# A change to a kernel

A Trainium2 kernel in raw Bass for eight cores. Each change is traced through the code before it is run; then its result is given, and at the end why.

## The inputs

From the reference program:

~~~python
kernel_name = 'mk_hybrid_d1_jaxref_1024_8b525a'
~~~

The reference program's inputs, by name, type and shape, before any split over the cores:

~~~text
L0_attn_a_x: float32 [8, 2048, 1024]
L0_attn_a_w_q: float32 [1024, 1024]
L0_attn_a_w_k: float32 [1024, 1024]
L0_attn_a_w_v: float32 [1024, 1024]
L0_attn_a_w_o: float32 [1024, 1024]
L0_attn_b_Wq: float32 [1024, 1024]
L0_attn_b_Wk: float32 [1024, 1024]
L0_attn_b_Wv: float32 [1024, 1024]
L0_attn_b_Wo: float32 [1024, 1024]
L0_ffn_router_w: float32 [16, 1024]
L0_ffn_correction_bias: float32 [16]
L0_ffn_gate_w: float32 [16, 1024, 256]
L0_ffn_up_w: float32 [16, 1024, 256]
L0_ffn_down_w: float32 [16, 256, 1024]
L0_ffn_shared_gate_w: float32 [2048, 1024]
L0_ffn_shared_up_w: float32 [2048, 1024]
L0_ffn_shared_down_w: float32 [1024, 2048]
~~~

## The kernel

This version passes the check below. Parts that the changes do not touch are left out, as marked.

~~~python
import numpy as np
import ml_dtypes
import concourse.bass as bass
import concourse.mybir as mybir
from concourse.bass_utils import run_bass_kernel_spmd
F32 = mybir.dt.float32
BF16 = mybir.dt.bfloat16
AF = mybir.ActivationFunctionType
ALU = mybir.AluOpType
AX = mybir.AxisListType
BF = ml_dtypes.bfloat16
S = 2048
H = 1024
CC = 8
NH = 16
DH = 64
QCA = 512
NT = 16
NB = 80
RB = 5
SB = 16
UB = 16
NX = 5
NEB = 6
LAG = 3
SWAP = [i ^ 1 for i in range(32)]
NQA = 4
NE = 16
WINDOW = 256
ENGS = ("t", "v", "s", "g", "y")
ALL_STAGES = ("ln1", "attn_a", "ln2", "ffn1", "ln3", "attn_b", "ln4", "ffn2")
ORDER = [SB * (i % RB) + i // RB for i in range(NB)]
class Rec:
    def __init__(self, nc):
        self.nc = nc
        self.prog = {e: [] for e in ENGS}
        self.cnt = {}
        self.lastwait = {e: {} for e in ENGS}
        self.sems = {}
        self.owner = {}
        self.pw = [None] * 8
        self.pr = [[] for _ in range(8)]
    def sem(self, name, owner=None):
        self.cnt[name] = 0
        self.owner[name] = owner
    def tok(self, name):
        return (name, self.cnt[name])
    def op(self, eng, fn, waits=(), inc=None, n=1):
        lw = self.lastwait[eng]
        real = []
        for w in waits:
            if w is None:
                continue
            s_, v = w
            if v > 0 and lw.get(s_, 0) < v:
                real.append((s_, v))
                lw[s_] = v
        out_tok = None
        if inc is not None:
            self.cnt[inc] += n
            out_tok = (inc, self.cnt[inc])
        sems = self.sems
        def play(e, real=real, fn=fn, inc=inc, n=n):
            for s_, v in real:
                e.wait_ge(sems[s_], v)
            inst = fn(e)
            if inc is not None:
                if inst is None:
                    e.nop().then_inc(sems[inc], n)
                else:
                    inst.then_inc(sems[inc], n)
        self.prog[eng].append(play)
        return out_tok
    def dma(self, eng, out, in_, sem, waits=()):
        return self.op(eng, lambda e, o=out, i=in_: e.dma_start(out=o, in_=i),
                       waits=waits, inc=sem, n=16)
    def mmw(self, bank, fn, waits=(), start=True, stop=True, nowait=False, noinc=False):
        ws = list(waits)
        if start and not nowait:
            ws += self.pr[bank]
        do_inc = (stop and not noinc) or noinc == "force"
        tok = self.op("t", fn, ws, inc="mm" if do_inc else None)
        if start:
            self.pr[bank] = []
        if stop:
            self.pw[bank] = tok
        return tok
    def takepr(self, bank):
        r = self.pr[bank]
        self.pr[bank] = []
        return list(r)
    def twait(self, waits):
        self.op("t", lambda e: None, waits=waits)
    def prd(self, eng, bank, fn, waits=(), inc=None):
        inc = inc or {"v": "vec", "s": "act"}[eng]
        tok = self.op(eng, fn, list(waits) + [self.pw[bank]], inc=inc)
        self.pr[bank].append(tok)
        return tok
    def prd2(self, eng, banks, fn, waits=(), inc=None):
        inc = inc or {"v": "vec", "s": "act"}[eng]
        tok = self.op(eng, fn, list(waits) + [self.pw[b] for b in banks], inc=inc)
        for b in banks:
            self.pr[b].append(tok)
        return tok
def _blocked(wt):
    c, f = wt.shape
    return np.ascontiguousarray(
        wt.reshape(c // 128, 128, f // 128, 128).transpose(2, 1, 0, 3))
def host_prep(ins):
# ... lines 110 to 115 left out
    sgb = _blocked(np.ascontiguousarray(np.asarray(ins["L0_ffn_shared_gate_w"]).T))
# ... lines 117 to 131 left out
    d["cbias"] = np.ascontiguousarray(
        np.tile(np.asarray(ins["L0_ffn_correction_bias"]).astype(np.float32), (128, NE)))
# ... lines 134 to 160 left out
def build_nc(stages):
    nc = bass.Bass("TRN2", target_bir_lowering=False)
    ap = {}
    def din(name, shape, dtype=F32):
        ap[name] = nc.dram_tensor(name, list(shape), dtype, kind="ExternalInput").ap()
    AMATS = ("aq", "ak", "av", "ao", "bq", "bk", "bv", "bo")
# ... lines 167 to 179 left out
    yout = nc.dram_tensor("y", [NT, 128, H], F32, kind="ExternalOutput").ap()
    sc = {}
    sc["sgsu"] = nc.dram_tensor("sgsu_bf", [16, 128, 2048], BF16, kind="Internal").ap()
    sc["sd"] = nc.dram_tensor("sd_bf", [8, 128, 2048], BF16, kind="Internal").ap()
    sc["wex"] = nc.dram_tensor("wex_bf", [NE * 128, 6144], BF16, kind="Internal").ap()
    xr = nc.dram_tensor("xr", [S, H], BF16, kind="Internal").ap()
    ys = nc.dram_tensor("ys", [NB * 128, H], F32, kind="Internal").ap()
    sb = {}
    def sbt(name, shape, dtype, off=None):
        if off is None:
            sb[name] = nc.alloc_sbuf_tensor(name, list(shape), dtype)
        else:
            sb[name] = nc.alloc_sbuf_tensor_at(name, list(shape), dtype, offset=off)
        return sb[name]
# ... lines 194 to 210 left out
    RX = R4 + 24704
    RY = RX + 8192
    RZ = [RY + 8192]
    top = nc.sbuf_top
    ph_id = [0]
    def at(name, shape, dtype, off):
        nbytes = int(np.prod(shape[1:])) * (2 if dtype == BF16 else 4)
        assert off + nbytes <= top, f"SBUF overflow at {name}: {off + nbytes - top} over"
        return sbt(f"{name}_{ph_id[0]}", shape, dtype, off=off)
    def own(name, shape, dtype):
        o = RZ[0]
        nbytes = int(np.prod(shape[1:])) * (2 if dtype == BF16 else 4)
        RZ[0] += (nbytes + 31) // 32 * 32
        return at(name, shape, dtype, o)
# ... lines 225 to 235 left out
    PPf = [nc.alloc_psum_tensor(f"PP{i}", [128, 1024], F32) for i in range(4)]
    P = [PPf[i // 2][:, 512 * (i % 2):512 * (i % 2) + 512] for i in range(8)]
    k = Rec(nc)
    k.sem("mm", "t")
    k.sem("act", "s")
    k.sem("vec", "v")
    for s_ in ("dcst", "dcs", "dst", "dcb", "xr", "yst0", "yst1", "yst2"):
        k.sem(s_, "y")
    for i in range(NT):
        k.sem(f"dx{i}", "y")
    for i in range(8):
        k.sem(f"sy{i}", "y")
        k.sem(f"sg{i}", "g")
    for s_ in ["gcst", "fcs", "fce", "su0", "su1"] + [f"xst{i}" for i in range(NX)] + [f"wx{i}" for i in range(RB)] + [f"cg{i}" for i in range(6)]:
        k.sem(s_, "g")
    for m in range(3):
        for i in range(2):
            k.sem(f"aw{m}{i}", "g")
    for i in range(8):
        k.sem(f"wo{i}", "g")
    bound = {}
    cst_tok = [None]
    eps_tok = [None]
    rw_tok = [None]
    xt = [None] * NT
    def xcol(cc, t0, n):
        o = (t0 // 1024) * CC * 1024 + cc * 1024 + t0 % 1024
        return sb["xn"][:, o:o + n]
    def emit_load(pre):
        k.dma("y", sb["cbf_sb"][:], ap["cbf"], "dcst")
        k.dma("y", sb["msk_sb"][:], ap["msk"], "dcst")
        cst_tok[0] = k.dma("y", sb["cf_sb"][:], ap["cf"], "dcst")
        for t in range(NT):
            xt[t] = k.dma("y", sb["x"][:, t * H:(t + 1) * H], ap["xin"][t], f"dx{t}")
            if t == 7:
                k.dma("y", pre["cos"][:], ap["cos"], "dcs")
                pre["cs_tok"] = k.dma("y", pre["sin"][:], ap["sin"], "dcs")
        k.op("v", lambda e: e.memset(sb["ones_bf"][:], 1.0), inc="vec")
        eps_tok[0] = k.op("v", lambda e: e.memset(sb["eps_sb"][:], 1e-5), inc="vec")
    def cast_pieces():
        out = []
        for name, sem in (("sgsu", "fcs"), ("sd", "fcs"), ("wex", "fce")):
# ... lines 278 to 283 left out
            for r in range(0, src.shape[0], rows):
                out.append(lambda wait, d=dst[r:r + rows], s_=src[r:r + rows], sem=sem:
                           k.dma("g", d, s_, sem, waits=[wait]))
        return out
    class Norm:
        def __init__(self, rows):
            self.rows = rows
            self.tm = [None] * NT
            self.fm = [None] * NT
            self.agg = [None] * NT
            self.rst = [None] * 4
            self.last = [None] * NT
            self.nm = [None] * 4
        def stats(self, t):
            for h in range(2):
                s_ = k.op("v", lambda e, h=h: e.bn_stats(
                    sb["lnst"][:, t % 4 * 12 + 6 * h:t % 4 * 12 + 6 * h + 6],
                    sb["x"][:, t * H + 512 * h:t * H + 512 * h + 512]), waits=[xt[t]], inc="vec")
            self.agg[t] = k.op("v", lambda e: e.bn_aggr(
                sb["lnmv"][:, 2 * t:2 * t + 2], sb["lnst"][:, t % 4 * 12:t % 4 * 12 + 12]),
                waits=[s_], inc="vec")
        def rstd(self, g):
            r = sb["lnr"][:, 4 * g:4 * g + 4]
            mv3 = sb["lnmv"][:].rearrange("p (t c) -> p t c", c=2)
            a1 = k.op("s", lambda e: e.activation(
                r, mv3[:, 4 * g:4 * g + 4, 1], AF.Ln, bias=sb["eps_sb"][:, 0:1]),
                waits=[self.agg[4 * g + 3], eps_tok[0]], inc="act")
            self.rst[g] = k.op("s", lambda e: e.activation(r, r, AF.Exp, scale=-0.5),
                               waits=[a1], inc="act")
        def shift(self, g):
            mv3 = sb["lnmv"][:].rearrange("p (t c) -> p t c", c=2)
            self.nm[g] = k.op("v", lambda e: e.scalar_tensor_tensor(
                sb["lnm"][:, 4 * g:4 * g + 4], mv3[:, 4 * g:4 * g + 4, 0], -1.0,
                sb["lnr"][:, 4 * g:4 * g + 4], ALU.mult, ALU.mult), waits=[self.rst[g]], inc="vec")
        def norm_s(self, t):
            n = len(self.rows)
            self.tm[t] = k.op("s", lambda e: e.activation(
                self.rows[t % n], sb["x"][:, t * H:(t + 1) * H], AF.Identity,
                bias=sb["lnm"][:, t:t + 1], scale=sb["lnr"][:, t:t + 1]),
                waits=[self.nm[t // 4], xt[t], self.last[t - n] if t >= n else None], inc="act")
        def norm(self, t):
            n = len(self.rows)
            self.tm[t] = k.op("v", lambda e: e.tensor_scalar(
                self.rows[t % n], sb["x"][:, t * H:(t + 1) * H],
                sb["lnmv"][:, 2 * t:2 * t + 1], sb["lnr"][:, t:t + 1],
                ALU.subtract, ALU.mult),
                waits=[self.rst[t // 4], self.last[t - n] if t >= n else None], inc="vec")
        def keep(self, t):
            self.kept = k.dma("y", xr[t * 128:(t + 1) * 128], self.rows[t], "xr", waits=[self.tm[t]])
        def turn(self, t):
            bnk = 4 + t % 2
            pT = P[bnk].bitcast(BF16)
            src = self.rows[t % len(self.rows)]
            for cc in range(CC):
                self.last[t] = k.mmw(bnk, lambda e, cc=cc: e.transpose(
                    pT[:, cc * 128:cc * 128 + 128], src[:, cc * 128:cc * 128 + 128], ident),
                    waits=[self.tm[t], cst_tok[0]], start=(cc == 0), stop=(cc == CC - 1))
            fm = sb["xn"][:, (t // 8) * 8192:(t // 8) * 8192 + 8192].rearrange(
                "p (c s) -> p c s", c=CC)[:, :, (t % 8) * 128:(t % 8) * 128 + 128]
            self.fm[t] = k.prd("s", bnk, lambda e: e.copy(
                fm, pT.rearrange("p (c s) -> p c s", c=CC)))
    def attn_alloc(mode):
# ... lines 346 to 372 left out
        def loadw(m, c, wait=()):
            pre["wtok"][(m, c)] = k.dma("g", pre["w"][m][c % 2][:], ap[pre["mats"][m]][c],
                                        f"aw{m}{c % 2}", waits=[pre["wfree"].get((m, c - 2))] + list(wait))
        def loadwo(j, wait):
            pre["wtok"][(3, j)] = k.dma("g", pre["wo"][j], ap[pre["mats"][3]][j], f"wo{j}", waits=wait)
        pre["loadw"], pre["loadwo"] = loadw, loadwo
        return pre
    def emit_attn(pre, ln, lead, paced):
        a = pre["a"]
        Q, K, V, eb, em = pre["Q"], pre["K"], pre["V"], pre["eb"], pre["em"]
        aoT, aot, sq, rp = pre["aoT"], pre["aot"], pre["sq"], pre["rp"]
        wtok, wfree = pre["wtok"], pre["wfree"]
        blk2 = sb["cbf_sb"][:, 256:258]
        mask = sb["msk_sb"]
        identf = sb["cf_sb"][:, 128:256]
        sel = sb["cf_sb"][0:4, 256:512]
        one = sb["ones_bf"][:, 0:1]
        ones_tok = None
        for i in range(2):
            vv = V[i][:].rearrange("p (t c) -> p t c", c=65)[:, :, 64:65]
            ones_tok = k.op("v", lambda e, vv=vv: e.memset(vv, 1.0), inc="vec")
        entry = [k.tok("vec"), k.tok("act")]
        entry = [pre.get("early", entry)] + [entry] * 7
        pfree = {}
        pj = {"last": 6, "open": False, "short": 0}
        def bank():
            pj["short"] += 1
            if not pj["open"] and pj["short"] > 2:
                return 6 + pj["short"] % 2
            return 13 - pj["last"]
        def proj_bank():
            pj["last"], pj["open"], pj["short"] = 13 - pj["last"], True, 0
            return pj["last"]
        def mm(out, lhsT, rhs, waits=(), start=True, stop=True, inc=False):
            return k.op("t", lambda e: e.matmul(out, lhsT, rhs, start=start, stop=stop),
                        waits=waits, inc="mm" if inc else None)
        def vec(fn, waits):
            return k.op("v", fn, waits=waits, inc="vec")
        info = {c: {} for c in range(CC)}
        now = [None]
        vq = {}
        def follow(n, fn):
            if now[0] is None or n == 0:
                fn()
            else:
                vq.setdefault(now[0] + n, []).append(fn)
# ... lines 419 to 421 left out
        def proj_units(c, m, qc):
# ... lines 423 to 425 left out
            def part(lo):
                def go():
# ... lines 428 to 451 left out
                        def turn():
                            st["t"] = vec(lambda e: e.tensor_mul(
                                rp[1][:], rp[1][:], pre["sin"][:, q0:q0 + QCA]), [t2])
                        def join():
                            info[c][(m, qc)] = rp_tok[0] = vec(lambda e: e.tensor_add(
                                dst, rp[0][:], rp[1][:]), [t1, st["t"], old])
                        follow(1, turn)
                        follow(2, join)
                    else:
                        info[c][(m, qc)] = k.op("s", lambda e: e.copy(dst, P[bnk]),
                                                waits=[tk, old] + entry[c], inc="act")
                        pfree[bnk] = [info[c][(m, qc)]]
                    s_ = sq[m][qc % 2]
                    def square():
                        info[c][("sq", m, qc)] = vec(lambda e: e.tensor_mul(s_[:], dst, dst),
                                                     [info[c][(m, qc)], sqfree.get((m, qc % 2))])
# ... lines 468 to 470 left out
        def norm_unit(c, qc):
            def go():
                bnk = bank()
                w0 = pfree[bnk]
                for m in range(2):
                    for i in range(4):
                        tk = mm(P[bnk][:, m * 8 + 2 * i:m * 8 + 2 * i + 2],
                                sq[m][qc % 2][:, 128 * i:128 * i + 128], blk2,
                                w0 + [info[c][("sq", m, qc)], cst_tok[0]], inc=(i == 3))
                    sqfree[(m, qc % 2)] = tk
                na = pre["nacc"][c % 2]
                src = P[bnk][:, 0:16].rearrange("p (m i h) -> p m h i", m=2, h=2)
                out = na[:].rearrange("p (m h q) -> p m h q", m=2, h=2)[:, :, :, qc]
                t = vec(lambda e: e.tensor_reduce(out, src, AX.X, ALU.max), [tk])
                pfree[bnk] = [t]
                info[c][("nrm", qc)] = t
            return go
        def bias_units(c):
            st = {}
            def red():
                na = pre["nacc"][c % 2]
                st["r"] = vec(lambda e: e.tensor_reduce(
                    pre["nred"][:], na[:].rearrange("p (x q) -> p x q", q=4), AX.X, ALU.max),
                    [info[c][("nrm", q)] for q in range(NQA)])
            def tr():
                bnk = bank()
                tk = mm(P[bnk][0:4, 0:128], pre["nred"][:], identf, pfree[bnk] + [st["r"], cst_tok[0]],
                        inc=True)
                st["m"] = vec(lambda e: e.tensor_reduce(pre["nmax"][:], P[bnk][0:4, 0:128], AX.X,
                                                        ALU.max), [tk])
                pfree[bnk] = [st["m"]]
            def fin():
                bnk = bank()
                for hh in range(2):
                    tk = mm(P[bnk][:, hh:hh + 1], sel[:, 128 * hh:128 * hh + 128], pre["nmax"][:],
                            pfree[bnk] + [st["m"]], inc=True)
                t = vec(lambda e: e.tensor_reduce(pre["bias"][:, c % 2:c % 2 + 1], P[bnk][:, 0:2],
                                                  AX.X, ALU.min), [tk, info[c].get("old_exp")])
                pfree[bnk] = [t]
                info[c]["bias"] = t
            return [red, tr, fin]
        def v_group(c, g):
            st = {}
            def part(i):
                def go():
                    t = 4 * g + i
                    if i == 0:
                        st["b"] = proj_bank()
                    bnk = st["b"]
                    w = pre["w"][2][c % 2]
                    for cc in range(CC):
                        tk = mm(P[bnk][:, 128 * i:128 * i + 128], xcol(cc, t * 128, 128),
                                w[:, cc * 128:cc * 128 + 128],
                                (pfree[bnk] if i == 0 else []) + [wtok[(2, c)], ln.fm[t]] if cc == 0 else [],
                                i == 0 and cc == 0, i == 3 and cc == CC - 1, i == 3 and cc == CC - 1)
                    if i < 3:
                        return
                    pj["open"], pj["short"] = False, 0
                    dst = V[c % 2][:, 520 * g:520 * g + 520].rearrange("p (x c) -> p x c", c=65)[:, :, 0:64]
                    src = P[bnk].rearrange("p (x c) -> p x c", c=64)
                    info[c]["v"] = k.op("s", lambda e: e.copy(dst, src),
                                        waits=[tk, pvfree.get(c - 2)] + entry[c], inc="act")
                    pfree[bnk] = [info[c]["v"]]
                    if g == 3:
                        wfree[(2, c)] = tk
                        if c + 2 < CC:
                            pre["loadw"](2, c + 2)
                return go
            return [part(i) for i in range(4)]
        def v_unit(c, t):
            def go():
# ... lines 542 to 548 left out
                src = P[bnk][:, 0:128].rearrange("p (h c) -> p h c", c=64)
                ev = vec(lambda e: e.tensor_copy(dst, src), [tk, pvfree.get(c - 2)] + entry[c])
                pfree[bnk] = [ev]
                info[c]["v"] = ev
                if t == NT - 1:
                    wfree[(2, c)] = tk
                    if c + 2 < CC:
                        pre["loadw"](2, c + 2)
            return go
        def chunk_units(c):
            u = []
            if not a:
                vg = [[(f, False) for f in v_group(c, g)] for g in range(NQA)]
                nu = [(norm_unit(c, q), False) for q in range(NQA)]
                bu = [(b_, False) for b_ in bias_units(c)]
                for qc in range(NQA):
                    for m in range(2):
                        p = [(f, False) for f in proj_units(c, m, qc)]
                        if m == 0 and c and qc:
                            n_ = 1 if qc < 3 else 3
                            p.insert(n_, nu[qc - 1])
                        elif m == 0 and qc > 1:
                            p.insert(1 if qc == 2 else 3, nu[0 if qc == 2 else 2])
                        u += p
                    if qc < 2:
                        u += vg[qc]
                    elif qc == 2:
                        u += vg[2][:1] + ([] if c else [nu[1]]) + vg[2][1:]
                u += vg[3][:2] + [nu[3], vg[3][2], bu[0], vg[3][3], bu[1], bu[2]]
                return u, []
            for qc in range(NQA):
                for m in range(2):
                    p = proj_units(c, m, qc)
                    u += [(f, i == len(p) - 1) for i, f in enumerate(p)]
                    if m == 0 and qc:
                        u.insert(len(u) - 1, (norm_unit(c, qc - 1), False))
            u += [None, None, None, (norm_unit(c, NQA - 1), False)]
            for b_ in bias_units(c):
                u += [None, None, (b_, False)]
            return u, [v_unit(c, t) for t in range(NT)]
# ... lines 589 to 593 left out
        texp, tmask, econs, s_tok = {}, {}, {}, {}
# ... lines 595 to 598 left out
        def scores(j):
# ... lines 600 to 623 left out
            texp[j] = k.op("s", lambda e: e.activation(
                dst, src, AF.Exp, bias=pre["bias"][:, c % 2:c % 2 + 1], scale=0.125),
                waits=[s_tok[j], info[c]["bias"], econs.get(j - NEB)], inc="act")
            if c + 2 < CC:
                info[c + 2]["old_exp"] = texp[j]
# ... lines 629 to 647 left out
        def evacuate(O3, r, dst, waits, key):
            t1 = vec(lambda e: e.reciprocal(r, O3[:, :, :, 64]), waits)
            return vec(lambda e: e.tensor_tensor(
                dst, O3[:, :, :, 0:64],
                r.rearrange("p h (q c) -> p h q c", c=1).broadcast_to(dst.shape), ALU.mult),
                [t1, aot_free.get(key)])
        def transposes(c, qc, src, tok):
            def go():
                bnk = bank()
                pT = P[bnk].bitcast(BF16)
                for i in range(4):
                    tk = k.op("t", lambda e, i=i: e.transpose(
                        pT[:, i * 128:i * 128 + 128], src[:, i * 128:i * 128 + 128], ident),
                        waits=pfree[bnk] + [tok], inc="mm" if i == 3 else None)
                aot_free[(c * NQA + qc) % 2] = tk
                ao_tok[0] = vec(lambda e: e.tensor_copy(
                    aoT[:, c * S + qc * QCA:c * S + qc * QCA + QCA], pT[:, 0:512]),
                                [tk])
                pfree[bnk] = [ao_tok[0]]
            return go
        def values(j):
            c, qc, kt = steps[j]
            b_ = eb[j % NEB]
            v = V[c % 2]
            need = [texp[j], info[c]["v"], ones_tok]
            need += start[4] + start[5] if j < 2 else []
            tk = None
            if a:
                for hh in range(2):
                    vh = v[:, kt * 130 + 65 * hh:kt * 130 + 65 * hh + 65]
                    for i in range(4):
                        qt = 4 * qc + i
                        E = b_[:, hh * 512 + 128 * i:hh * 512 + 128 * i + 128]
                        o = P[4 + hh][:, 65 * i:65 * i + 65]
                        w = need + ([oev.get(c * NQA + qc - 1)] if kt == 0 else [])
                        st_, last = kt == 0 and i == 0, i == 3
                        if kt < qt:
                            tk = mm(o, E, vh, w, st_, False, last)
                        else:
                            if kt == qt:
                                tk = mm(o[:, 0:64], em[kt % 4][:, 128 * hh:128 * hh + 128], vh[:, 0:64],
                                        w + [tmask[j]], st_, False, True)
                                st_ = False
                                if hh:
# ... lines 692 to 721 left out
                dst = src[:, 128 * (kt % 4):128 * (kt % 4) + 128].rearrange("p (h q c) -> p h q c", h=2, q=1)
                oev[c * NT + kt] = evacuate(O3, r, dst, [tk], n % 2)
                if kt % 4 == 3:
                    soon.setdefault(j + LAG + 2, []).append(transposes(c, kt // 4, src, oev[c * NT + kt]))
        lead(0)
        start = None
        uq, uv = chunk_units(0)
        ready = 0
        for n_, p in enumerate(uq):
            g = sum(n_ >= m for m in ((8, 17, 26) if a else (12, 24, 37)))
            if n_ == 0:
                start = [k.takepr(b) for b in range(8)]
                pfree.update({6: start[6], 7: start[7]})
            while ready < g:
                ready += 1
                lead(ready)
                start = [start[b] + k.takepr(b) for b in range(8)]
            if p is None:
                uv.pop(0)()
            else:
                p[0]()
        for f in uv:
            f()
        uq, uv = [], []
        nv = 0
        late = []
        for j in range(len(steps) + LAG + 4):
            c, i = j // per, j % per
            now[0] = j
            if j < len(steps):
                if i == 0:
                    uq, uv = chunk_units(c + 1) if c + 1 < CC else ([], [])
                scores(j)
                paced(j, texp[j])
            hold = a and (j - LAG) % NT == 0 and LAG < j < len(steps)
            while nv <= j - LAG and nv < len(steps) and not hold:
                values(nv)
                nv += 1
            for f in vq.pop(j, []):
                f()
            if 0 < j <= len(steps):
                masks(j - 1)
            if j == per:
                for jj in (6, 7):
                    pre["loadwo"](jj, [k.tok("mm")])
            if j == per * (CC - 1) + LAG + 1:
                for jj in range(6):
# ... lines 769 to 814 left out
    def ffn_alloc():
# ... lines 816 to 820 left out
        f["yst"] = [at(f"yst{i}", (128, H), F32, R2 + 4096 * i) for i in range(3)]
        f["xsl"] = [sb["xn"][:, 6144 + H * i:6144 + H * i + H] for i in range(2)]
        f["xsl"].append(at("xsl2", (128, H), BF16, R2 + 28672)[:])
        f["xsl"] += [at(f"xsl{i}", (128, H), BF16, R2 + 6144 + 2048 * i)[:] for i in (3, 4)]
        f["xT"] = [at(f"xT{i}", (128, H), BF16, RX + 2048 * i) for i in range(2)]
        f["oa"] = [at(f"oa{i}", (128, 512), BF16, RX + 2304 * i) for i in range(3)]
        f["ob"] = [at(f"ob{i}", (128, 640), BF16, RX + 2304 * i + 1024) for i in range(3)]
        f["hb"] = [at(f"hb{i}", (128, 256), BF16, RX + 4096 + 512 * i) for i in range(2)]
        f["hT"] = [at(f"hT{i}", (128, 256), BF16, RX + 5120 + 512 * i) for i in range(2)]
        f["sib"] = [at(f"sib{i}", (128, 256), BF16, RX + 6144 + 512 * i) for i in range(2)]
        f["hh"] = at("hh", (128, 16 * 1024), BF16, R3)
        f["sgb"] = [at(f"sgb{i}", (128, 2048), BF16, RY + 4096 * i) for i in range(2)]
        f["wx"] = [at(f"wx{i}", (128, 6144), BF16, R4 + 12288 * i)[:] for i in range(2)]
        f["wx"].append(sb["xn"][:, 0:6144])
        f["wx"].append(at("wx3", (128, 6144), BF16, R2 + 16384)[:])
        f["wx"].append(f["hh"][:, 6144:12288])
        f["cg"] = [at(f"cg{i}", (128, H), F32, R4 + 4096 * i + (64 if i == 5 else 0)) for i in range(6)]
        o = R4
        for n in ("scT", "sbT", "msk", "cnt", "ctm", "cb", "c1", "c2", "slm", "eq"):
            f[n] = at(n, (128, 256), F32, o)
            o += 1024
# ... lines 842 to 854 left out
        f["hi"] = at("hi", (128, 64), BF16, o + 640)
        assert o + 768 <= R4 + 24576
        f["cbias"] = at("cbias", (128, 256), F32, RX + 7168)
        f["lx"] = at("lx", (128, NB), mybir.dt.int32, RX + 7168)
        gone = [k.tok("mm"), k.tok("vec"), k.tok("act")]
        f["tcb"] = k.dma("y", f["cbias"][:], ap["cbias"], "dcb", waits=gone)
        f["tsg"] = {}
        f["sgfree"] = gone
        return f
    def load_sg(f, i, wait=()):
        f["tsg"][i] = k.dma("g", f["sgb"][i % 2][:], sc["sgsu"][i % 16], f"su{i % 2}",
                            waits=[("fcs", k.cnt["fcs"])] + list(wait))
    def emit_ffn(f, ln, nxt, pre):
        cast_s = ("fcs", k.cnt["fcs"])
        cast_e = ("fce", k.cnt["fce"])
        load_sg(f, 1, [k.tok("mm")])
        tsd = {}
        def load_sd(wait, eng, chunks):
            for n in chunks:
                tsd[n] = k.dma(eng, f["sdb"][:, n * 2048:n * 2048 + 2048], sc["sd"][n], f"s{eng}{n}",
                               waits=[cast_s] + wait)
        load_sd([ln.kept, ln.last[NT - 1]], "y", (4, 5, 6, 7, 0, 1, 2, 3))
# ... lines 877 to 887 left out
        def vop(fn, waits=(), eng="v"):
            def go():
                st["v"] = k.op("v", fn, waits=[st["v"]] + [w() if callable(w) else w for w in waits],
                               inc="vec")
            bg.append(go)
        def re(apx):
            return apx.rearrange("p (t e) -> p t e", e=16)
        def bc(apx, shape, axis):
            pat = {1: "p (b a) -> p b a", 2: "p (a b) -> p a b"}[axis]
            return apx.rearrange(pat, b=1).broadcast_to(shape)
        TT = lambda o, a, b, op: (lambda e: e.tensor_tensor(o, a, b, op))
        sb4 = f["sbT"][:].rearrange("p (t g j) -> p t g j", g=4, j=4)
        def g4v(n):
            return f[n][:].rearrange("p (t g) -> p t g", g=4)
# ... lines 902 to 935 left out
        def counts():
            k.mmw(7, lambda e: e.matmul(P[7][:, 0:256], ltri, f["mkb"][:], start=True, stop=True),
                  waits=[st["v"], cst_tok[0]])
            k.mmw(7, lambda e: e.matmul(P[7][:, 256:512], sb["ones_bf"][:], f["mkb"][:],
                                        start=True, stop=True), nowait=True)
            st["v"] = k.prd("v", 7, lambda e: e.tensor_copy(f["c1"][:], P[7][:, 256:512]),
                            waits=[st["v"]])
            st["v"] = k.prd("v", 7, lambda e: e.tensor_copy(f["slm"][:], P[7][:, 0:256]),
                            waits=[st["v"]])
# ... lines 945 to 952 left out
        for i, s_ in enumerate((1, 2, 4, 8)):
# ... lines 954 to 965 left out
        for i, s_ in enumerate((1, 2, 4, 8)):
# ... lines 967 to 1003 left out
        def marks(t):
            A = f["oa"][t % 3][:].rearrange("p (k r) -> p k r", k=4)
            B = f["ob"][t % 3][:].rearrange("p (x k b) -> p x k b", x=2, k=4)
# ... lines 1007 to 1016 left out
            def tok_():
                omm[("v", t)] = st["v"]
            return tok_
        def sums(t):
            def go():
                B = f["ob"][t % 3][:].rearrange("p (x k b) -> p x k b", x=2, k=4)
                for kk in range(4):
                    omm[t] = k.mmw(7, lambda e, kk=kk: e.matmul(
                        P[7][:, 0:2 * NB].rearrange("p (x b) -> p x b", x=2),
                        f["oa"][t % 3][:, 128 * kk:128 * kk + 128], B[:, :, kk, :],
                        start=(t == 0 and kk == 0), stop=(t == NT - 1 and kk == 3)),
                        waits=[omm[("v", t)]], start=(t == 0 and kk == 0), stop=(kk == 3))
            return go
# ... lines 1030 to 1035 left out
        def lists():
            n = f["eq"]
            ta = k.prd("v", 7, lambda e: e.tensor_copy(n[:, 0:2 * NB], P[7][:, 0:2 * NB]), waits=[st["v"]])
            tb = k.op("v", lambda e: e.tensor_scalar(n[:, 160:240], n[:, 80:160], 0.0, 16512.0,
                                                     ALU.is_equal, ALU.mult), waits=[ta], inc="vec")
            tc = k.op("v", lambda e: e.scalar_tensor_tensor(
                n[:, 0:80], n[:, 80:160], 128.0, n[:, 0:80], ALU.mult, ALU.add), waits=[ta], inc="vec")
            st["v"] = k.op("v", lambda e: e.scalar_tensor_tensor(
                f["lx"][:], n[:, 0:80], -128.0, n[:, 160:240], ALU.add, ALU.add), waits=[tb, tc], inc="vec")
        wtok, adone, cdone = {}, {}, {}
        def reg(e, n):
            if n not in bound:
                bound[n] = e.to_reg(n)
            return bound[n]
        def load_w(b, wait=()):
            wtok[b] = k.op("g", lambda e: e.indirect_dma_start(
                f["wx"][b % RB], None, sc["wex"],
                bass.IndirectOffsetOnAxis(f["wi"][:, ORDER[b]:ORDER[b] + 1], 0),
                bounds_check=reg(e, NE * 128 - 1), oob_is_err=False),
                waits=[cdone.get(b - RB), st["v"], cast_e] + list(wait), inc=f"wx{b % RB}", n=16)
        def run_bg(n):
            for _ in range(n):
                if bg:
                    bg.pop(0)()
# ... lines 1060 to 1063 left out
        def shared_units(h, banks):
            units = []
            def unit(hc, q, gu, i):
                def go():
                    n = 16 * h + hc
                    bnk = banks[rot[0] % len(banks)]
                    rot[0] += 1
                    q0 = (2 * h + q) * QCA
                    for cc in range(CC):
                        tk = k.mmw(bnk, lambda e, cc=cc: e.matmul(
                            P[bnk], f["sgb"][n % 2][:, gu * 1024 + cc * 128:gu * 1024 + cc * 128 + 128],
                            xcol(cc, q0, QCA),
                            start=(cc == 0), stop=(cc == CC - 1)),
                            waits=[f["tsg"][n]] + ln.fm[4 * (2 * h + q):4 * (2 * h + q) + 4],
                            start=(cc == 0), stop=(cc == CC - 1))
                    s_ = (2 * hc + q) % 2
                    if gu == 0:
                        sil_free[s_] = k.prd("s", bnk, lambda e: e.activation(
                            f["sil"][s_][:], P[bnk], AF.Silu), waits=[sil_free[s_]])
                    else:
                        sil_free[s_] = k.prd("v", bnk, lambda e: e.tensor_mul(
                            f["hh"][:, hc * 1024 + q * QCA:hc * 1024 + q * QCA + QCA],
                            f["sil"][s_][:], P[bnk]), waits=[sil_free[s_], hh_free[0], hh_gone[0]])
                        hh_tok[(hc, q)] = sil_free[s_]
                        if q == 1:
                            if n + 2 < 32:
                                load_sg(f, n + 2, [tk])
                return go
            i = 0
            for hc in range(16):
                for q in range(2):
                    for gu in range(2):
                        units.append(unit(hc, q, gu, i))
                        i += 1
            return units
        parts = [0] * NT
        def finished(t):
            if nxt:
                nxt.stats(t)
                if t % 4 == 3 and t < NT - 1:
                    nxt.rstd(t // 4)
            else:
                store(t)
        def part(t):
            parts[t] += 1
            if parts[t] == 6:
                finished(t)
        def add_down(t, fh, bnk):
            xa = sb["x"][:, t * H + fh * 512:t * H + fh * 512 + 512]
            xt[t] = k.prd("v", bnk, lambda e: e.tensor_add(xa, xa, P[bnk]), waits=[xt[t]])
            part(t)
        def down(h, passes, banks, after):
            nb = 0
            for tiles, fh in passes:
                for t in tiles:
                    bnk = banks[nb % len(banks)]
                    tl = t - 8 * h
                    for hc in range(16):
                        hh_free[0] = k.mmw(bnk, lambda e, hc=hc, tl=tl, bnk=bnk, fh=fh: e.matmul(
                            P[bnk], f["hh"][:, hc * 1024 + tl * 128:hc * 1024 + tl * 128 + 128],
                            f["sdb"][:, fh * 8192 + hc * 512:fh * 8192 + hc * 512 + 512],
                            start=(hc == 0), stop=(hc == 15)),
                            waits=[tsd[4 * fh + hc // 4], hh_tok[(hc, tl // 4)]],
                            start=(hc == 0), stop=(hc == 15))
                    add_down(t, fh, bnk)
                    after(nb)
                    nb += 1
# ... lines 1131 to 1141 left out
        def load_xs(b, wait=()):
            xtok[b] = k.op("g", lambda e: e.indirect_dma_start(
                f["xsl"][b % NX], None, xr,
                bass.IndirectOffsetOnAxis(f["lx"][:, ORDER[b]:ORDER[b] + 1], 0),
                bounds_check=reg(e, S - 1), oob_is_err=False),
                waits=[st["v"], ln.kept, tdone.get(b - NX)] + list(wait), inc=f"xst{b % NX}", n=16)
        def after0(n):
            if n == 7:
                load_w(3, [hh_free[0]])
                load_xs(2, [hh_free[0]])
# ... lines 1152 to 1162 left out
        def stage_t(b):
            pT = P[2].bitcast(BF16)
            for cc in range(CC):
                tdone[b] = k.mmw(2, lambda e, cc=cc: e.transpose(
                    pT[:, cc * 128:cc * 128 + 128], f["xsl"][b % NX][:, cc * 128:cc * 128 + 128], ident),
                    waits=[xtok[b]], start=(cc == 0), stop=(cc == CC - 1))
            xT_tok[b] = k.prd("s", 2, lambda e: e.copy(f["xT"][b % 2][:], pT),
                              waits=[adone.get(b - 2)])
            if b + NX < NB:
                load_xs(b + NX)
# ... lines 1173 to 1186 left out
        def stage_b(b):
            pT = P[5].bitcast(BF16)
            for j in range(2):
                hb_free[b] = k.mmw(5, lambda e, j=j: e.transpose(
                    pT[:, j * 128:j * 128 + 128], f["hb"][b % 2][:, j * 128:j * 128 + 128], ident),
                    waits=[hb_tok[b]], start=(j == 0), stop=(j == 1))
            hT_tok[b] = k.prd("s", 5, lambda e: e.copy(f["hT"][b % 2][:], pT[:, 0:256]),
                              waits=[hT_free.get(b - 2)])
# ... lines 1195 to 1224 left out
        comb = []
        ahead = []
        slot_tok = []
        def gather(n):
            def go():
                i = n % 6 if n < 54 or not nxt else 2 * (n % 3) + 1
                tg = k.op("g", lambda e: e.indirect_dma_start(
                    f["cg"][i][:], None, ys, bass.IndirectOffsetOnAxis(f["sli"][:, n:n + 1], 0)),
                    waits=gone + [cg_free[i]], inc=f"cg{i}", n=16)
                slot_tok.append((i, tg))
            return go
        def combine(n):
            def go():
                t = n // 4
                i, tg = slot_tok[n]
                xa = sb["x"][:, t * H:(t + 1) * H]
                xt[t] = k.op("v", lambda e: e.scalar_tensor_tensor(
                    xa, f["cg"][i][:], f["w4"][:, n:n + 1], xa, ALU.mult, ALU.add),
                    waits=[tg, xt[t]], inc="vec")
                cg_free[i] = xt[t]
                part(t)
            return go
        for n in range(4 * NT):
            ahead.append(gather(n))
            comb.append(combine(n))
        def run_comb(n):
            for _ in range(n):
                if comb:
                    comb.pop(0)()
                done = 4 * NT - len(comb)
                deep = 5 if done < 48 or not nxt else 2
                while ahead and len(slot_tok) < done + deep:
                    ahead.pop(0)()
        def group(g, last):
            if nxt and not last:
                nxt.shift(g)
                for t in range(4 * g, 4 * g + 4):
                    nxt.norm_s(t)
            elif nxt:
                for t in range(4 * g, 4 * g + 4):
                    nxt.turn(t)
        quad = (range(8, 12), range(12, 16))
        gone = [yst_tok[NB - 1], yst_tok[NB - 2], yst_tok[NB - 3], cdone[NB - 1]]
        hh_gone[0] = cdone[NB - 1]
        def after(n):
            run_comb(2)
            if n == 3:
                group(1, False)
            if n == 6:
                group(1, True)
            if n == 12 and nxt:
                for t in quad[0]:
                    nxt.norm(t)
            if n == 11 and pre:
                for m in range(3):
                    pre["loadw"](m, 0, [hh_free[0]])
        for _ in range(5):
            ahead.pop(0)()
        ubanks += [2, 3]
        for n, u in enumerate(units):
            u()
            if n >= 4:
                if n % 3 < 2:
                    run_comb(1)
                elif n < 27:
                    load_sd(gone, "g", (n // 3 - 1,))
            if n == 30:
                group(0, False)
            if n == 33:
                group(0, True)
        down(1, [(quad[0], 0), (quad[0], 1), (quad[1], 1), (quad[1], 0)], [0, 1, 2, 3, 6, 7], after)
        run_comb(len(comb))
        if pre:
            pre["down"] = hh_free[0]
            pre["early"] = [cg_free[0], cg_free[2], cg_free[4]]
    def store(t):
        k.dma("y", yout[t], sb["x"][:, t * H:(t + 1) * H], "dst", waits=[xt[t]])
    stages = [s_ for s_ in stages if not s_.startswith("ln")]
    pre = attn_alloc("a")
    emit_load(pre)
    for m in range(3):
        pre["loadw"](m, 0)
    rw_tok[0] = k.dma("g", sb["rw"][:], ap["rwT"], "gcst", waits=[xt[7]])
    ln = Norm(pre["rows"])
    casts = cast_pieces()
    ncast = len(casts)
    def rows_a(g, turns):
        for t in range(4 * g, 4 * g + 4):
            ln.norm_s(t)
            if turns and t > 4 * g:
                ln.turn(t - 1)
        if turns:
            ln.turn(4 * g + 3)
    def stats_a(g):
        for t in range(4 * g, 4 * g + 4):
            ln.stats(t)
            if g and t == 4 * g:
                ln.shift(g - 1)
                rows_a(g - 1, g == 1)
        ln.rstd(g)
    def lead_a(g):
# ... lines 1326 to 1342 left out
        for _ in range(5):
            casts.pop(0)(ln.agg[NT - 1] or xt[NT - 1])
    def paced_a(j, tok):
        while casts and (ncast - len(casts)) * 440 < (j - 8) * ncast:
            casts.pop(0)(tok)
    lead, paced = lead_a, paced_a
    for n, st_ in enumerate(stages):
# ... lines 1350 to 1354 left out
            def hook(t):
                ln.stats(t)
                if t % 4 == 3:
                    ln.rstd(t // 4)
                if t >= 5:
                    ln.norm(t - 5)
                    ln.keep(t - 5)
                if t >= 6:
                    ln.turn(t - 6)
# ... lines 1364 to 1369 left out
        else:
            last = n == len(stages) - 1
            pre = None if last else attn_alloc("b")
            nxt = None if last else Norm(pre["rows"])
            emit_ffn(f, ln, nxt, pre)
            ln = nxt
            def lead(g):
                if g == 0:
                    for m in range(3):
                        pre["loadw"](m, 1, [pre["down"]])
                if g == 2:
                    for t in range(8, 12):
                        ln.turn(t)
                if g == 3:
                    ln.rstd(3)
                    for t in range(12, 16):
                        ln.norm(t)
                        ln.turn(t)
            paced = lambda j, tok: None
    k.op("y", lambda e: None, waits=[("dst", 16 * NT)])
    for name in list(k.cnt):
        k.sems[name] = nc.alloc_semaphore(name)
    with nc.Block() as block:
        @block.tensor
        def _(e):
            for f in k.prog["t"]:
                f(e)
        @block.vector
        def _(e):
            for f in k.prog["v"]:
                f(e)
        @block.scalar
        def _(e):
            for f in k.prog["s"]:
                f(e)
        @block.gpsimd
        def _(e):
            for f in k.prog["g"]:
                f(e)
        @block.sync
        def _(e):
            for f in k.prog["y"]:
                f(e)
    return nc
def kernel(**inputs):
    return _run(inputs, list(ALL_STAGES))
def _run(inputs, stages, cores=None):
    hp = host_prep(inputs)
    x = np.asarray(inputs["L0_attn_a_x"])
    B = x.shape[0]
# ... lines 1420 to 1433 left out
~~~

## The check

Each version is built for the chip and then run in the instruction-level simulator with its race detector on. The run must end, and the outputs must be finite and agree with the reference within bounds. A version can fail by a data race, a semaphore race, a deadlock, NaN or inf, wrong values, a read of memory that it has not written, or a refusal by the build. The simulator fills memory that was never written with NaN and refuses most reads of bytes that still belong to an earlier tile.

## Change 1, to the kernel above

~~~diff
--- before.py
+++ after.py
@@ -246,7 +246,7 @@
     for i in range(8):
         k.sem(f"sy{i}", "y")
         k.sem(f"sg{i}", "g")
-    for s_ in ["gcst", "fcs", "fce", "su0", "su1"] + [f"xst{i}" for i in range(NX)] + [f"wx{i}" for i in range(RB)] + [f"cg{i}" for i in range(6)]:
+    for s_ in ["gcst", "fcs", "fce", "su0", "su1", "su2", "su3"] + [f"xst{i}" for i in range(NX)] + [f"wx{i}" for i in range(RB)] + [f"cg{i}" for i in range(6)]:
         k.sem(s_, "g")
     for m in range(3):
         for i in range(2):
@@ -387,12 +387,13 @@
         identf = sb["cf_sb"][:, 128:256]
         sel = sb["cf_sb"][0:4, 256:512]
         one = sb["ones_bf"][:, 0:1]
-        ones_tok = None
-        for i in range(2):
+        ones_tok = {}
+        def ones(i, waits):
             vv = V[i][:].rearrange("p (t c) -> p t c", c=65)[:, :, 64:65]
-            ones_tok = k.op("v", lambda e, vv=vv: e.memset(vv, 1.0), inc="vec")
+            ones_tok[i] = k.op("v", lambda e, vv=vv: e.memset(vv, 1.0), waits, inc="vec")
         entry = [k.tok("vec"), k.tok("act")]
         entry = [pre.get("early", entry)] + [entry] * 7
+        ones(0, entry[0])
         pfree = {}
         pj = {"last": 6, "open": False, "short": 0}
         def bank():
@@ -557,7 +558,7 @@
             return go
         def chunk_units(c):
             u = []
-            if not a:
+            if not a or c == 0:
                 vg = [[(f, False) for f in v_group(c, g)] for g in range(NQA)]
                 nu = [(norm_unit(c, q), False) for q in range(NQA)]
                 bu = [(b_, False) for b_ in bias_units(c)]
@@ -669,7 +670,7 @@
             c, qc, kt = steps[j]
             b_ = eb[j % NEB]
             v = V[c % 2]
-            need = [texp[j], info[c]["v"], ones_tok]
+            need = [texp[j], info[c]["v"], ones_tok[c % 2]]
             need += start[4] + start[5] if j < 2 else []
             tk = None
             if a:
@@ -728,7 +729,7 @@
         uq, uv = chunk_units(0)
         ready = 0
         for n_, p in enumerate(uq):
-            g = sum(n_ >= m for m in ((8, 17, 26) if a else (12, 24, 37)))
+            g = sum(n_ >= m for m in (12, 24, 37))
             if n_ == 0:
                 start = [k.takepr(b) for b in range(8)]
                 pfree.update({6: start[6], 7: start[7]})
@@ -742,6 +743,8 @@
                 p[0]()
         for f in uv:
             f()
+        entry[1:] = [[k.tok("vec"), k.tok("act")]] * 7
+        ones(1, entry[1])
         uq, uv = [], []
         nv = 0
         late = []
@@ -829,7 +832,8 @@
         f["hT"] = [at(f"hT{i}", (128, 256), BF16, RX + 5120 + 512 * i) for i in range(2)]
         f["sib"] = [at(f"sib{i}", (128, 256), BF16, RX + 6144 + 512 * i) for i in range(2)]
         f["hh"] = at("hh", (128, 16 * 1024), BF16, R3)
-        f["sgb"] = [at(f"sgb{i}", (128, 2048), BF16, RY + 4096 * i) for i in range(2)]
+        f["sgb"] = [at(f"sgb{i}", (128, 2048), BF16, RY + 4096 * i)[:] for i in range(2)]
+        f["sgb"] += [sb["xn"][:, 2048 * i:2048 * i + 2048] for i in range(2)]
         f["wx"] = [at(f"wx{i}", (128, 6144), BF16, R4 + 12288 * i)[:] for i in range(2)]
         f["wx"].append(sb["xn"][:, 0:6144])
         f["wx"].append(at("wx3", (128, 6144), BF16, R2 + 16384)[:])
@@ -861,8 +865,10 @@
         f["tsg"] = {}
         f["sgfree"] = gone
         return f
+    def sg_slot(n):
+        return n % 2 if n < 22 else (n - 22) % 4
     def load_sg(f, i, wait=()):
-        f["tsg"][i] = k.dma("g", f["sgb"][i % 2][:], sc["sgsu"][i % 16], f"su{i % 2}",
+        f["tsg"][i] = k.dma("g", f["sgb"][sg_slot(i)], sc["sgsu"][i % 16], f"su{sg_slot(i)}",
                             waits=[("fcs", k.cnt["fcs"])] + list(wait))
     def emit_ffn(f, ln, nxt, pre):
         cast_s = ("fcs", k.cnt["fcs"])
@@ -1071,7 +1077,7 @@
                     q0 = (2 * h + q) * QCA
                     for cc in range(CC):
                         tk = k.mmw(bnk, lambda e, cc=cc: e.matmul(
-                            P[bnk], f["sgb"][n % 2][:, gu * 1024 + cc * 128:gu * 1024 + cc * 128 + 128],
+                            P[bnk], f["sgb"][sg_slot(n)][:, gu * 1024 + cc * 128:gu * 1024 + cc * 128 + 128],
                             xcol(cc, q0, QCA),
                             start=(cc == 0), stop=(cc == CC - 1)),
                             waits=[f["tsg"][n]] + ln.fm[4 * (2 * h + q):4 * (2 * h + q) + 4],
@@ -1086,8 +1092,10 @@
                             f["sil"][s_][:], P[bnk]), waits=[sil_free[s_], hh_free[0], hh_gone[0]])
                         hh_tok[(hc, q)] = sil_free[s_]
                         if q == 1:
-                            if n + 2 < 32:
+                            if n < 22 and n + 2 not in f["tsg"]:
                                 load_sg(f, n + 2, [tk])
+                            elif n + 4 < 32:
+                                load_sg(f, n + 4, [tk])
                 return go
             i = 0
             for hc in range(16):
@@ -1267,7 +1275,9 @@
         gone = [yst_tok[NB - 1], yst_tok[NB - 2], yst_tok[NB - 3], cdone[NB - 1]]
         hh_gone[0] = cdone[NB - 1]
         def after(n):
-            run_comb(2)
+            run_comb(1 + n % 2 if nxt else 2)
+            if n == 0:
+                group(0, True)
             if n == 3:
                 group(1, False)
             if n == 6:
@@ -1278,6 +1288,8 @@
             if n == 11 and pre:
                 for m in range(3):
                     pre["loadw"](m, 0, [hh_free[0]])
+        for n in (24, 25):
+            load_sg(f, n, gone)
         for _ in range(5):
             ahead.pop(0)()
         ubanks += [2, 3]
@@ -1290,11 +1302,12 @@
                     load_sd(gone, "g", (n // 3 - 1,))
             if n == 30:
                 group(0, False)
-            if n == 33:
-                group(0, True)
         down(1, [(quad[0], 0), (quad[0], 1), (quad[1], 1), (quad[1], 0)], [0, 1, 2, 3, 6, 7], after)
-        run_comb(len(comb))
+        if not nxt:
+            run_comb(len(comb))
+        f["rest"] = lambda n: run_comb(min(n, len(comb)))
         if pre:
+            assert len(comb) <= 11
             pre["down"] = hh_free[0]
             pre["early"] = [cg_free[0], cg_free[2], cg_free[4]]
     def store(t):
@@ -1377,10 +1390,14 @@
                 if g == 0:
                     for m in range(3):
                         pre["loadw"](m, 1, [pre["down"]])
+                if g == 1:
+                    f["rest"](4)
                 if g == 2:
                     for t in range(8, 12):
                         ln.turn(t)
+                    f["rest"](4)
                 if g == 3:
+                    f["rest"](4)
                     ln.rstd(3)
                     for t in range(12, 16):
                         ln.norm(t)
~~~

### Trace

1. The hunks, in order.
   - Semaphores `su2`, `su3` are added.
   - `ones_tok` becomes a dict. V[0]'s ones memset waits `entry[0]`; V[1]'s moves after chunk 0.
   - `chunk_units(0)` takes the grouped order in mode a too, and the lead thresholds become 12, 24, 37 for both modes.
   - `values` waits `ones_tok[c % 2]`.
   - `entry[1:]` is retaken after chunk 0.
   - `sgb` gains slots 2 and 3 in `xn[:, 0:4096]`, with `sg_slot` and a new load schedule.
   - `after` runs 1 or 2 combines, and `group(0, True)` moves from unit 33 to `after(0)`.
   - Loads 24 and 25 are issued early.
   - Leftover combines run through `f["rest"]` in `lead(1..3)`.

2. Slot arithmetic. n=20→0, 21→1, 22→0, 23→1, 24→2, 25→3, 26→0, 27→1, 28→2, 31→1. For n<22, `n + 2 not in f["tsg"]` holds, since the highest such target is 23 and the preloaded 24 and 25 lie above it. So n=20 loads 22 and n=21 loads 23. From n=22 the `elif` loads n+4: 22→26 (slot 0), 24→28 (slot 2), 27→31 (slot 1); 28 onward loads nothing. Every n is loaded once into the slot its matmuls read. Each refill waits `tk`, the last gu=1, q=1 matmul of the slot's previous user, and that matmul had waited on the previous load. One DMA at a time is therefore in flight on each `su` semaphore.

3. Can loads 24 and 25 hit live bytes? `xn[:, 0:4096]` is first-half tokens, then `wx` slot 2 (last block 77). The load waits `gone`, which includes `cdone[NB-1]`. `cdone` is what `load_w` uses to free a weight slot, and block 79 follows 77 on the PE, where the Trainium skill's TensorE page says matmuls complete in program order. Units of h=1 read `xcol` with t0≥1024, offset 8192 and up. `xsl` 0 and 1 start at 6144. No overlap remains.

4. Can the next norm's transposed rows overwrite slots 2 and 3 too early? `turn(0..3)` writes across `xn[:, 0:8192]` by a ScalarE copy. It now sits in `after(0)`, emitted after every unit and one down tile. The copy waits `self.pw[bank]`, the token of transposes queued on the PE behind those units, so all reads of slots 2 and 3 are complete. Banks 4 and 5 are not in the down list `[0, 1, 2, 3, 6, 7]`. `group(1, True)` at n=6 comes later still. In ffn2 `nxt` is None and groups do nothing.

5. Combine count. A list of 64 units would give 40 combines in the unit loop plus 24 in `after`, which leaves none. `units` is consumed in lines left out; if 16 run earlier, 48 remain, giving 29 + 24 = 53 and 11 left, the assert's limit. Either way the assert bounds the leftovers at 11.

6. Is `rst[2]` set when `after(12)` calls `nxt.norm(8..11)`? A None there would drop the wait. After n=12 come 2+1+2=5 more, so with at least 53 done at the end, at least 48 are done at n=12. Combine 47 is the last for tile 11; its two down parts finished by nb=7. `run_comb` precedes the norm in `after`, so `finished(11)` has called `rstd(2)`. For `group(1, False)` at n=3, 29+6=35 covers the 32 combines of tiles 0 to 7. The margin at n=12 is zero, yet sufficient.

7. Gather slots. From n=54, slots are 1, 3, 5. With 53 done, combines 48, 50 and 52 have freed cg slots 0, 2 and 4 for the last time, so `pre["early"]` holds final tokens. With depth 2, gather 57 (slot 1) is issued after combine 55, behind combine 54, the slot's prior reader; `cg_free[i]` is set at emission in time.

8. Leftover gathers now overlap chunk 0 of attention b. Does chunk 0 write cg 1, 3 or 5? cg 5 is at R4+20480+64, and R4's extent of 24704 equals four 4096-byte tiles plus two 4160-byte V tiles. That fits Q0, Q1, K0, K1, V0, V1 in turn, putting cg 1, 3, 5 under index-1 tiles. `attn_alloc` is left out, so this is an inference from the sizes. Index-1 tiles are first written in chunk 1 under `entry[1]`, retaken after the rests with the vector token of the last combine. `ones(1, entry[1])` is moved for the same reason. V0 ends at 16384+4160=20544, exactly where cg 5 starts.

9. Index and weight tables. Gathers and combines in `lead` read `f["sli"]` and `f["w4"]`, whose placement lies in left-out lines. Whether chunk 0's scratch covers them cannot be settled from the print.

10. Rest order. `lead(1)` and `lead(2)` run 4 each and `lead(3)` the remaining 3 before `ln.rstd(3)`. Combine 63 finishes tile 15, whose `stats(15)` sets `agg[15]`; `norm(12..15)` follows `rst[3]`. Tiles 8 to 11 turn in `lead(2)` from rows already normalised. `lead`'s `f` supplies the closure; ffn2's allocation reuses R4 and belongs after attention, though that line is not printed.

11. Mode a with the grouped order. The old threshold 8 and the insertion indices imply four parts per projection. Then qc=0 takes 12 units, qc=1 ends at 24 and qc=2 starts there; `lead(3)` at 37 precedes qc=3 at 38. `vg[g]` reads `ln.fm[4g+i]` after `lead(g)`. Its destination 520g, in 65-wide groups, matches `kt * 130 + 65 * hh` in `values`. `nu[0]` precedes qc=2's square and `nu[1]` qc=3's, so `sqfree` is set. In `v_group` one start clears the bank; later column ranges then overwrite on clear bits, as the PSUM page describes. `vg[2]` straddles `nu[1]` with `open` true, and `bank()` returns the other bank.

12. Deadlock. Every wait names a token emitted earlier in the program, and queues follow emission order, so no cycle forms. Gathers behind `loadw(m, 1)` wait on down matmuls already emitted.

13. Weighing. No printed line yields a race, missing wait or wrong slot. The riskiest access is the `sgb` load into `xn[:, 0:4096]`: `gone` closes its start, and moving `group(0, True)` behind the units closes its end. The unseen placement of `sli`, `w4` and attention scratch leaves residual doubt. The forecast is a pass.

Verdict before the run: it passes the check (chance of passing: 74 in 100).

### Result

The version passed the check. It also gave the right result on a Trainium2 chip.

## Why change 1 passed

A near version failed with a data race:

~~~text
RaceCondition: Single-core race (core 0)
WRITE(V0_3_171) without proper synchronization with prior op READ(cg4_2_121) which is DVE instruction #1447, but this WRITE is only synchronized with DVE instructions through #1445.
Prior Instruction I-24713 : DVE TensorScalarPtr out=[dt.float32@x_set+13312:[[16384, 128], [1, 1024]]] in=[dt.float32@cg4_2_121_set:[[1024, 128], [1, 1024]], dt.float32@w4_0_51_set+52:[[64, 128], [1, 1]], dt.float32@x_set+13312:[[16384, 128], [1, 1024]]] op0=AluOpType.mult reverse0=False op1=AluOpType.add reverse1=False apply_transpose=False is_tensor_scalar_addr=False is_scalar_tensor_tensor=True is_tensor_tensor_scan=False negate_second_output=False  update:S[vec]++1
[cut]
~~~

From that version to this one:

~~~diff
--- before.py
+++ after.py
@@ -389,10 +389,10 @@
         one = sb["ones_bf"][:, 0:1]
         ones_tok = {}
-        def ones(i):
+        def ones(i, waits):
             vv = V[i][:].rearrange("p (t c) -> p t c", c=65)[:, :, 64:65]
-            ones_tok[i] = k.op("v", lambda e, vv=vv: e.memset(vv, 1.0), inc="vec")
-        ones(0)
+            ones_tok[i] = k.op("v", lambda e, vv=vv: e.memset(vv, 1.0), waits, inc="vec")
         entry = [k.tok("vec"), k.tok("act")]
         entry = [pre.get("early", entry)] + [entry] * 7
+        ones(0, entry[0])
         pfree = {}
         pj = {"last": 6, "open": False, "short": 0}
@@ -745,5 +745,5 @@
             f()
         entry[1:] = [[k.tok("vec"), k.tok("act")]] * 7
-        ones(1)
+        ones(1, entry[1])
         uq, uv = [], []
         nv = 0
~~~

`V[0]` shares bytes with `cg[4]`: the near run's race is `WRITE(V0_3_171)` against `READ(cg4_2_121)`. That read is combine 52, because `w4` has offset 52, `x` offset 13312 is tile 13, and 52 % 6 = 4.

By the trace's count the change leaves 53 combines done before attention b, so combine 52 is the last one queued. The memset of V[0]'s ones follows on the same engine. Without a wait, nothing raised the Vector engine's observed count past #1445, while the read is #1447.

The line that keeps it right is `ones(0, entry[0])`. In attention b `entry[0]` is `pre["early"]`, whose `cg_free[4]` is combine 52's token.

The starting kernel's memset also had no wait. There every combine was queued before it, combine 53 included, since `run_comb(len(comb))` ran any that `after` had left; combine 53 waits `xt[13]`, the token of combine 52.

The rule comes from the message: the checker wants synchronization, such as a semaphore wait, even between two Vector engine instructions when one overwrites what the other reads. The Trainium skill's Vector page measures only reads after writes as unsafe there. Whether this write after a read would do harm on a chip is not run.

The trace in hindsight. The forecast was right. Steps 7 and 8 came nearest. They found that `pre["early"]` holds final tokens and that V0 begins at R4 + 16384. That is where cg 4 lies, though step 8 does not say so; the message's pair confirms the overlap. Yet no step tested the memset of V[0] against combine 52: step 8 only says `ones(1, entry[1])` moved "for the same reason", and step 13 ranked the `sgb` load as riskiest.

Step 5's open count is likely settled: had no combines been left, combine 53 would have ordered the read before the memset. Step 8's layout and step 9's tables rested on left-out lines. The pass reports no clash over `sli` or `w4` in the simulator, and the chip gave the right result.

To carry over. When work is deferred past the start of a phase that reuses its buffers, find the last reader of each reused buffer and check that the first write, a small memset on the same engine included, is ordered after that reader, as by a wait on its token.
